# A change to a kernel

A Trainium2 kernel in raw Bass. Each change is traced through the code before it is run; then its result is given, and at the end why.

## The inputs

From the reference program:

~~~python
kernel_name = 'mk_recurrent_d1_jaxref_r4_3ddf59'
~~~

The reference program's inputs, by name, type and shape:

~~~text
L0_attn_hidden_states: float32 [4, 1024, 256]
L0_attn_attn_norm_w: float32 [256]
L0_attn_Wq: float32 [256, 1024]
L0_attn_Wk: float32 [256, 1024]
L0_attn_Wv: float32 [256, 1024]
L0_attn_Wo: float32 [1024, 256]
L0_attn_attn_out_norm_w: float32 [128]
L0_attn_mlp_norm_w: float32 [256]
L0_attn_Wgate: float32 [256, 1024]
L0_attn_Wup: float32 [256, 1024]
L0_attn_Wdown: float32 [1024, 256]
L0_ffn_w_gate: float32 [704, 256]
L0_ffn_w_up: float32 [704, 256]
L0_ffn_w_down: float32 [256, 704]
~~~

## The kernel

This version passes the check below. Parts that the changes do not touch are left out, as marked.

~~~python
from contextlib import ExitStack
import concourse.bass as bass
from concourse import mybir
ALU = mybir.AluOpType
ACT = mybir.ActivationFunctionType
AX_X = mybir.AxisListType.X
F32 = mybir.dt.float32
F32R = mybir.dt.float32r
U32 = mybir.dt.uint32
I32 = mybir.dt.int32
P = 128
BANK = 512
QUAD = 32
QUADS = P // QUAD
# ... lines 15 to 19 left out
HI, LO = 0, 1
PRODUCTS = ((HI, HI), (HI, LO), (LO, HI))
# ... lines 22 to 42 left out
def build(nc, x, attn_w, Wq, Wk, Wv, Wo, out_w, mlp_w, Wgate, Wup, Wdown, w_gate, w_up, w_down, out):
    batches, tokens, D = x.shape
    HD = Wq.shape[1]
    H = HD // P
    KD = D // P
# ... lines 48 to 50 left out
    T4 = -(-N4 // P)
    N4P = T4 * P
    HALF4 = N4 // 2
    G4 = N4 // FP4_GROUP
    CH = BANK // P
    TB = CH * P
    HALVES = tokens // TB
    BLOCKS = batches * HALVES
    STEPS = HALVES * H
    assert HALVES == 2 and H == 8 and CH == 4 and KD == 2 and FT == 2 * CH
    ROW = D + 1
    GX = D // FP4_GROUP
    WCOLS = KD * HD
    NET4 = N4 * D
    PIECE4 = NET4 // (HALVES * P)
    assert batches == 4 and PIECE4 * HALVES * P == NET4 and PIECE4 % FP4_GROUP == 0 and PIECE4 <= CH * D
    PIECE = INTER // batches
# ... lines 68 to 72 left out
    kept_xq = nc.dram_tensor("kept_xq", (BLOCKS, P, CH, D), F32).ap()
# ... lines 74 to 77 left out
    with ctx:
        def sb(name, shape, dt):
            return ctx.enter_context(nc.sbuf_tensor(name, shape, dt))
        def sem(name):
            return ctx.enter_context(nc.semaphore(name))
# ... lines 83 to 95 left out
        wdown4 = r_o[:, 0:2 * T4 * D].rearrange("p (a f n) -> p a f n", a=2, f=T4)
# ... lines 97 to 103 left out
        hqT = hid_r.cut(2, T4, P)
# ... lines 105 to 114 left out
        x_in = one.cut(CH, D)
        v_sb = one.cut(2, CH, BANK)
        xn = one.cut(2, CH, D)
        h_sb = one.cut(CH, D)
# ... lines 119 to 123 left out
        attn = one.cut(CH, P)
# ... lines 125 to 128 left out
        x2 = one.cut(CH, ROW)
# ... lines 130 to 132 left out
        v_at = CH * D
# ... lines 134 to 139 left out
        small = one.cut(12, CH)
        xq_new = one.cut(CH * D)
# ... lines 142 to 144 left out
        grid = h_sb.rearrange("p c d -> p (c d)")
        leaving = one.cut(QUADS, 2, CH * QUAD)
        arriving = r_gate4[:, 0:2 * TB].bitcast(F32).rearrange("p (a i x) -> p a i x", a=QUADS, i=2)
        gu_piece = xq_new[:, 0:2 * PIECE].rearrange("p (i n) -> p i n", i=2)
        k_perm, o_perm = (leaving[:, :, i, :].rearrange("p a (c e) -> p c a e", c=CH) for i in range(2))
        k_landed, o_landed = (arriving[:, :, i, :].rearrange("p a (c e) -> p c a e", c=CH) for i in range(2))
        o_plain = leaving[:, :, 1, :]
        assert CH == QUADS
        two = Arena(work, WORK)
        raw_gate4, raw_up4 = (two.cut(T4, D) for _ in range(2))
        xq = two.cut(CH, D)
        x2a = two.cut(CH, ROW)
        raw_down4 = [two.cut(N4P)]
        two.at = v_at + 2 * CH * BANK + CH * D
# ... lines 159 to 163 left out
        xb = two.cut(CH, D)
        res = two.cut(CH, D)
        h2 = two.cut(CH, D)
        g4 = two.cut(CH, D)
# ... lines 168 to 173 left out
        assert two.at <= 2 * T4 * D and v_at + 2 * CH * BANK + CH * D >= 2 * T4 * D + CH * (D + ROW) + N4P
        ps = ctx.enter_context(nc.psum_tensor("ps", [P, 8, BANK], F32))
# ... lines 176 to 180 left out
                    a, b = b, a
                done = pe.matmul(out_ap, a, b, start=first and n == 0, stop=last and n == 2,
                                 skip_group_check=skip)
            return done
        B_Q, B_K, B_V, B_SCORE, B_STATE, B_O, B_Y = 0, 1, 2, 3, 4, 5, 6
        B_TURN = B_V
# ... lines 187 to 192 stand in the diff
        w_parts = [(1, 0, FIRST), (0, 0, FIRST), (2, 0, BANK), (1, FIRST, HD), (0, FIRST, HD), (3, 0, D), (2, BANK, HD)]
        projections = ((Wq, wq), (Wk, wk), (Wv, wv), (Wo, wo))
        w_loaded = [sem(f"weight_part{i}_loaded") for i in range(len(w_parts))]
        w_hi, w_ready = sem("weight_hi_done"), sem("weight_ready")
        gu_loaded, gu_hi, gu_ready = sem("wgate_up_loaded"), sem("wgate_up_hi"), sem("wgate_up_ready")
# ... lines 198 to 204 stand in the diff
        q_done, q_ready = sem("q_done"), sem("q_ready")
        k_done, k_ready = sem("k_done"), sem("k_ready")
        v_done, v_ready = sem("v_done"), sem("v_ready")
        k_perm_ready, k_tok_ready = sem("k_perm_ready"), sem("k_tok_ready")
        leaving_clear, moved_out, moved_in = sem("leaving_clear"), sem("moved_out"), sem("moved_in")
        oT_ready, k_turned = sem("oT_ready"), sem("k_turned")
# ... lines 211 to 215 left out
        y_done, x2_summed, x2_sq_ready = sem("y_done"), sem("x2_summed"), sem("x2_sq_ready")
        x2_root_ready, x2_ready, x2_stored = sem("x2_root_ready"), sem("x2_ready"), sem("x2_stored")
        attn_cleared = sem("attn_cleared")
# ... lines 219 to 226 left out
        LNA, LNR = 0, 1
        OA, OR, OS, RO = 2, 3, 4, 5
        XA, XR, XS = 6, 7, 8
        HR = 9
# ... lines 231 to 234 left out
        B_GATE, B_UP, B_MLP, B_GATE4, B_UP4, B_TURN4, B_OUT4 = 0, 1, 2, 4, 5, 6, 7
# ... lines 236 to 246 left out
        h4_turned, hq_hi, hqT_ready = sem("h4_turned"), sem("hq_hi"), sem("hqT_ready")
        out4_done, g4_ready = sem("out4_done"), sem("g4_ready")
# ... lines 249 to 252 left out
        TURN_BANKS = (B_GATE4, B_UP4, B_GATE, B_UP)
        FIRST4 = min(T4, CH)
        FULL4, REST4 = N4 // P, N4 % P
        assert REST4 * 2 == P
        FIRST_TURN_BANKS = (B_TURN, B_O, B_Y, B_Y + 1)
        DOWN4_BANKS = (B_Q, B_Y)
        W4_BANKS = (B_Q, B_SCORE)
        def turned4(i, k):
            bank = (W4_BANKS if i < 2 else DOWN4_BANKS)[k]
            both = ps[:, bank:bank + 2, :].rearrange("p a b -> p (a b)")
            return both[:, 0:N4] if i < 2 else both[:, 0:N4P].rearrange("p (f n) -> p f n", n=P)
        def split4(i, part, k):
            return (wgate4, wup4)[i][:, part, k, :] if i < 2 else wdown4[:, part, :, k * P:(k + 1) * P]
        with nc.Block() as block:
            @block.sync
            def _(sp):
                sp.dma_start(x_in, x_blocks[0]).then_inc(x_loaded, 16)
                for i, (n, c0, c1) in enumerate(w_parts):
                    w = projections[n][0].rearrange("(k p) n -> p k n", p=P)
                    sp.dma_start(raw_w[n][:, :, c0:c1], w[:, :, c0:c1]).then_inc(w_loaded[i], 16)
# ... lines 273 to 277 left out
                sp.wait_ge(xn_ready, 1)
                sp.dma_start(x_in, x_blocks[1]).then_inc(x_loaded, 16)
                def exchange(value, o=None, turned_o=None, again=True):
                    if not again:
                        sp.wait_ge(leaving_clear, 1)
# ... lines 283 to 288 left out
                    if o is not None:
                        sp.wait_ge(o_norm_ready, o)
                        sp.sem_inc(passed_sp, 1)
                    sp.dma_start(moved.rearrange("b p x -> p b x"), leaving.rearrange("p b i x -> p b (i x)"))\
                      .then_inc(moved_out, 16)
                    if again:
                        sp.wait_ge(k_tok_ready, value - 1)
                        sp.sem_inc(passed_sp, 1)
                    if turned_o is not None:
# ... lines 298 to 304 left out
                def attention_transfers(b, j, first, final):
# ... lines 306 to 308 left out
                    if not (final and j >= STEPS - LAG):
                        exchange(t0 + j + 2, t0 + j if not first or j else None,
                                 t0 + j - 1 if not first or j >= LAG else None)
# ... lines 312 to 315 left out
                        sp.sem_inc(passed_sp, 1)
                        for i, w in enumerate((Wgate, Wup)):
                            sp.dma_start(gu_piece[:, i, :], w[s * P:(s + 1) * P, bass.ds(b * PIECE, PIECE)])\
                              .then_inc(gu_loaded, 16)
                    if h == 2 and not first and not final:
                        sp.wait_ge(piece_ready, n)
# ... lines 322 to 327 stand in the diff
                        sp.wait_ge(xn_ready, n + 2)
                        sp.sem_inc(passed_sp, 1)
                        sp.dma_start(x_in, x_blocks[n + 2]).then_inc(x_loaded, 16)
                    if h == 4:
                        sp.wait_ge(x2_ready, n + 1)
                        sp.sem_inc(passed_sp, 1)
                        sp.dma_start(kept[(n + BLOCKS - 1) % BLOCKS], x2).then_inc(x2_stored, 16)
# ... lines 335 to 338 left out
                    if final and j == STEPS - CH + 1:
                        sp.wait_ge(piece_stored, 16 * (BLOCKS - HALVES) + 16)
                        sp.wait_ge(o_done, b * STEPS + STEPS - CH)
                        for i, raw in enumerate((raw_gate4, raw_up4)):
                            w = quant4[i * NET4:(i + 1) * NET4].rearrange("(r d) -> r d", d=D)
                            sp.dma_start(raw[:, 0:FULL4, :], w[0:FULL4 * P].rearrange("(k p) n -> p k n", p=P))\
                              .then_inc(w4_loaded[i], 16)
                            sp.dma_start(raw[0:REST4, FULL4, :], w[FULL4 * P:N4]).then_inc(w4_loaded[i], 16)
# ... lines 347 to 354 stand in the diff
                        attention_transfers(b + 1, j, False, False)
                for j in range(ROLL, STEPS):
                    attention_transfers(batches - 1, j, False, True)
                for k in range(D // P):
                    rows = quant4[2 * NET4 + k * P * N4:2 * NET4 + (k + 1) * P * N4].rearrange("(p n) -> p n", n=N4)
                    sp.dma_start(raw_down4[k][:, 0:N4], rows).then_inc(down4_loaded, 16)
# ... lines 361 to 364 left out
                sp.wait_ge(o_done, batches * STEPS)
# ... lines 366 to 371 left out
                sp.dma_start(kept[BLOCKS - 1], x2).then_inc(x2_stored, 16)
# ... lines 373 to 380 left out
                with sp.Fori(0, BLOCKS - 1) as n:
# ... lines 382 to 395 left out
            def _(pool):
                pool.memset(ident[:, :], 0.0).then_inc(s_const, 1)
                pool.memset(causal[:, :, :], 1.0).then_inc(s_const, 1)
                pool.memset(eps[:, :], EPS).then_inc(s_const, 1)
                pool.memset(leaving[:, :, 1, :], 0.0).then_inc(leaving_clear, 1)
                pool.wait_ge(s_const, 3)
                pool.affine_select(out=ident[:, :], in_=ident[:, :], compare_op=ALU.not_equal, fill=1.0,
# ... lines 403 to 417 stand in the diff
                pool.memset(raw_up4[REST4:P, FULL4, :], 0.0).then_inc(pads_clear, 1)
                pool.wait_ge(wdown_hi, 1)
                pool.tensor_tensor(wdown[:, LO, :, :], raw_wdown, wdown[:, HI, :, :].bitcast(F32),
                                   ALU.subtract).then_inc(wdown_ready, 1)
                pool.sem_inc(product_ready, 1)
                with pool.Fori(0, BLOCKS - 1) as n:
                    pool.wait_ge(sum_read, n + 2)
                    for c in range(CH):
                        pool.wait_ge(g4_ready, n * CH + c + 2)
                        pool.sem_inc(passed_pool, 1)
                        pool.tensor_tensor(res[:, c, :], res[:, c, :], g4[:, c, :], ALU.mult).then_inc(product_ready, 1)
# ... lines 429 to 435 left out
            def _(pe):
                def turn_h(k):
                    for c in range(CH):
                        done = pe.transpose(ps[:, H_BANKS[k], c * P:(c + 1) * P], h_sb[:, c, k * P:(k + 1) * P],
                                            ident[:, :])
                    done.then_inc(h_turned, 1)
                def project(w, bank, h, parity, done_sem, first=False):
                    for k in range(KD):
                        if first:
                            pe.wait_ge(hT_ready, k + 1)
                        done = split_product(pe, ps[:, bank, :], lambda a: w[:, a, k, h * P:(h + 1) * P],
                                             lambda a: hT[:, parity, a, k, :], "weight stationary",
                                             k == 0, k == KD - 1)
                    done.then_inc(done_sem, 1)
                def values(half, c, parity, bank=B_V):
                    for k in range(KD):
                        done = split_product(pe, ps[:, bank, :], lambda a: wv[:, a, k, half * BANK:(half + 1) * BANK],
                                             lambda a: hT[:, parity, a, k, c * P:(c + 1) * P],
# ... lines 454 to 460 left out
                def out_projection(h, value):
                    pe.wait_ge(onT_ready, value)
                    for c in range(CH):
                        done = split_product(pe, ps[:, B_Y + c // 2, (c % 2) * D:(c % 2 + 1) * D],
                                             lambda a: wo[:, a, h, :], lambda a: onT[:, a, c * P:(c + 1) * P],
                                             "activation stationary", h == 0 and c % 2 == 0,
# ... lines 467 to 472 stand in the diff
                turn_h(1)
                pe.wait_ge(w_ready, 1)
                project(wk, B_K, 0, 0, k_done, first=True)
                pe.wait_ge(w_ready, 2)
                project(wq, B_Q, 0, 0, q_done)
                pe.wait_ge(w_ready, 3)
                for c in range(CH):
                    values(0, c, 0, FIRST_V_BANKS[c])
                pe.wait_ge(w_ready, len(w_parts))
# ... lines 482 to 507 left out
                def attend(b, j, first, final):
# ... lines 509 to 512 left out
                    pe.wait_ge(k_tok_ready, t0 + j + 1)
# ... lines 514 to 519 left out
                    if h == CH - 1 and ahead:
                        pe.wait_ge(h_ready, n0 + s + 2)
# ... lines 522 to 528 left out
                    for c in range(CH):
                        pe.matmul(ps[:, B_O, c * P:(c + 1) * P], attn[:, c, :], v_sb[:, half, c, hv:hv + P],
                                  start=c == 0, stop=s == 0 and c == 0, skip_group_check=True)
                    for c in range(0 if s else 1, CH):
                        before = carry[:, h, :] if c == 0 else state[:, c - 1, :]
                        if c:
                            pe.wait_ge(state_ready, b * UPDATES + updates_before(j) + c)
                        done = pe.matmul(ps[:, B_O, c * P:(c + 1) * P], qT[:, j % 2, c * P:(c + 1) * P], before,
                                         start=False, stop=True, skip_group_check=True)
                    done.then_inc(o_done, 1)
                    if not first or j >= LAG:
                        if (j - LAG) % H == 0:
                            pe.wait_ge(x2_summed, n0 + s + 1)
                        out_projection((j - LAG) % H, t0 + j - 1)
                    if final and j > PLAIN:
                        turn_o(t0 + j)
                for j in range(ROLL):
# ... lines 546 to 552 stand in the diff
                            score_and_project(b, j + 1, False)
                    for j in range(ROLL):
                        score_and_project(b + 1, j, False)
                        attend(b + 1, j, False, False)
                    score_and_project(b + 1, ROLL, False)
                for j in range(ROLL, STEPS):
                    if j > ROLL:
                        score_and_project(batches - 1, j, True)
                    attend(batches - 1, j, False, True)
# ... lines 562 to 567 left out
                def swiglu(w, bank, f, done_sem):
                    for k in range(KD):
                        done = split_product(pe, ps[:, bank, :], lambda a: w[:, a, k, f * P:(f + 1) * P],
                                             lambda a: h2T[:, a, k, :], "weight stationary", k == 0, k == KD - 1)
                    done.then_inc(done_sem, 1)
                def gate_up(n, f):
# ... lines 574 to 577 left out
                    swiglu(wgate, B_GATE, f, gate_done)
# ... lines 579 to 581 left out
                def down(n, f):
# ... lines 583 to 586 left out
                    for c in range(CH):
                        done = split_product(pe, ps[:, B_MLP + c // 2, (c % 2) * D:(c % 2 + 1) * D],
# ... lines 589 to 593 left out
                def gate_up4(n, c, halves=(0, 1)):
                    for e in halves:
                        m = 2 * c + e
                        for w, bank, read, done_sem in ((wgate4, B_GATE4, s_gate4_ready, gate4_done),
# ... lines 598 to 600 left out
                            elif w is wgate4:
                                pe.wait_ge(xT_ready, n * TURNS + KD)
                            for k in range(KD):
                                done = split_product(pe, ps[:, bank, 0:HALF4],
# ... lines 605 to 608 left out
                def turn4(n, c):
                    pe.wait_ge(h4_quantized, n * CH + c + 1)
                    for f in range(T4):
                        if f == FIRST4:
                            pe.wait_ge(g4_ready, n * CH + c + 1)
                        bank = B_TURN4 if f < FIRST4 else B_OUT4
                        done = pe.transpose(ps[:, bank, (f % CH) * P:(f % CH + 1) * P],
                                            h4[:, c % 2, f * P:(f + 1) * P], ident[:, :])
                        if f == FIRST4 - 1 or f == T4 - 1:
                            done.then_inc(h4_turned, 1)
                def down4(n, c):
                    pe.wait_ge(hqT_ready, (n * CH + c) * 2 + 2)
                    for f in range(FULL4):
                        split_product(pe, ps[:, B_OUT4, 0:D], lambda a: wdown4[:, a, f, :],
                                      lambda a: hqT[:, a, f, :], "activation stationary", f == 0, False)
                    for a in (HI, LO):
# ... lines 625 to 630 stand in the diff
                                            ident[:, :])
                    done.then_inc(w4_turned, 1)
                pe.wait_ge(w4_loaded[0], 32)
                pe.wait_ge(pads_clear, 2)
                pe.wait_ge(attn_ready, batches * STEPS)
                pe.wait_ge(state_ready, batches * UPDATES)
                for k in range(KD):
                    turn_weights4(lambda f: raw_gate4[:, f, k * P:(k + 1) * P], k, W4_BANKS[k])
                out_projection(H - 2, batches * STEPS - 1)
                turn_o(batches * STEPS)
# ... lines 641 to 644 left out
                out_projection(H - 1, batches * STEPS)
# ... lines 646 to 651 left out
                pe.wait_ge(x2_summed, BLOCKS + 1)
# ... lines 653 to 661 left out
                def networks(n, final):
                    for c in range(CH):
# ... lines 664 to 677 left out
                        if c:
                            down4(n, c - 1)
                    if not final:
                        pe.wait_ge(h2_ready, n + 2)
                        pe.wait_ge(s_gate_ready, n * FT + FT)
                        turn_activations(KD)
                        pe.wait_ge(hm_ready, n * FT + FT)
                        turn_activations(KD + 1)
                    down(n, FT - 1)
# ... lines 687 to 693 stand in the diff
            @block.scalar
            def _(act):
# ... lines 696 to 702 stand in the diff
                def turned_hi(k, parity, value):
                    act.wait_ge(h_turned, value)
                    act.activation(hT[:, parity, HI, k, :], ps[:, H_BANKS[k], :], ACT.Copy,
                                   scale=nw_attn[:, k:k + 1]).then_inc(hT_hi, 1)
                def ln_sqrt(value):
                    act.wait_ge(ln_arg_ready, value)
                    act.activation(small[:, LNR, :], small[:, LNA, :], ACT.Sqrt).then_inc(ln_root_ready, 1)
                def copy_q(value, slot):
                    act.wait_ge(q_done, value)
                    act.activation(qT[:, slot, :], ps[:, B_Q, :], ACT.Copy).then_inc(q_ready, 1)
                def copy_k(value):
                    act.wait_ge(k_done, value)
                    act.activation(kT, ps[:, B_K, :], ACT.Copy).then_inc(k_ready, 1)
                def permute_k():
                    act.activation(k_perm,
                                   ps[:, B_K, :].rearrange("p (c b t) -> p c b t", b=QUADS, t=QUAD), ACT.Copy)\
                       .then_inc(k_perm_ready, 1)
                def copy_v(value, half, c, bank=B_V):
                    act.wait_ge(v_done, value)
                    act.activation(v_sb[:, half, c, :], ps[:, bank, :], ACT.Copy).then_inc(v_ready, 1)
                def o_hi(value):
                    act.wait_ge(oT_ready, value)
                    act.activation(onT[:, HI, :], oT.rearrange("p c n -> p (c n)"), ACT.Copy).then_inc(onT_hi, 1)
                def last_o_hi(value):
                    act.wait_ge(o_turned, value)
                    act.activation(onT[:, HI, :], ps[:, B_TURN, :], ACT.Copy).then_inc(onT_hi, 1)
                def o_root(value):
                    act.wait_ge(o_done, value)
                    for c in range(CH):
                        done = act.activation(squares[:, c, :], ps[:, B_O, c * P:(c + 1) * P], ACT.Square,
                                              accum_out=small[:, OS, c:c + 1])
                    done.then_inc(o_sq_ready, 1)
                    act.wait_ge(o_sq_ready, value)
                    act.activation(small[:, OR, :], small[:, OS, :], ACT.Sqrt, scale=1.0 / P, bias=eps[:, 0:1])\
                       .then_inc(o_root_ready, 1)
                def x2_root(value):
                    act.wait_ge(x2_summed, value)
                    for c in range(CH):
                        done = act.activation(squares16[:, c, :], x2[:, c, 0:D], ACT.Square,
                                              accum_out=small[:, XS, c:c + 1])
                    done.then_inc(x2_sq_ready, 1)
                    act.wait_ge(x2_sq_ready, value)
                    act.activation(small[:, XR, :], small[:, XS, :], ACT.Sqrt, scale=1.0 / D, bias=eps[:, 0:1])\
                       .then_inc(x2_root_ready, 1)
                def weight_hi(i):
                    n, c0, c1 = w_parts[i]
                    act.wait_ge(w_loaded[i], 16)
                    scale = nw_out[:, 0:1] if n == 3 else 1.0
                    act.activation(projections[n][1][:, HI, :, c0:c1], raw_w[n][:, :, c0:c1], ACT.Copy, scale=scale)\
                       .then_inc(w_hi, 1)
                def wgate_up_hi(b, s):
                    act.wait_ge(gu_loaded, 32 * (b * HALVES + s) + 32)
                    act.sem_inc(passed_act, 1)
                    act.activation(r_gate_up[:, HI, :, s, bass.ds(b * PIECE, PIECE)], gu_piece, ACT.Copy)\
                       .then_inc(gu_hi, 1)
                act.wait_ge(s_const, 5)
                act.activation(warm[:, :], eps[:, :], ACT.Sqrt)
                ln_sqrt(1)
# ... lines 761 to 769 stand in the diff
                copy_k(1)
                permute_k()
                for i in range(4, len(w_parts)):
                    weight_hi(i)
                copy_q(1, 0)
                act.wait_ge(w_ready, 5)
                for c in range(CH):
                    copy_v(c + 1, 0, c, FIRST_V_BANKS[c])
                def attention(b, j, first, final):
# ... lines 779 to 782 left out
                    if final and last:
                        act.wait_ge(k_turned, 1)
                        act.wait_ge(ds_done, t0 + j)
                        act.activation(k_tok, chunks(ps[:, B_K, :]), ACT.Copy).then_inc(k_tok_ready, 1)
                        last_o_hi(1)
                    else:
                        copy_k(t0 + j + 2)
                        if not (final and j == STEPS - LAG):
# ... lines 791 to 793 left out
                    if (not first or j >= LAG) and not (final and last):
# ... lines 795 to 804 left out
                    if final and last:
                        last_o_hi(LAG)
                    o_root(t0 + j + 1)
                    if h < 2 and ahead:
                        ln_sqrt((n0 + s) * 2 + 2 + h + 1)
                    if h == 2 and ahead:
# ... lines 811 to 817 stand in the diff
                        attention(b + 1, j, False, False)
                for j in range(ROLL, STEPS):
                    attention(batches - 1, j, False, True)
                def activations_hi(r, value, banks=TURN_BANKS):
                    act.wait_ge(x_turned, value)
                    to, scale = (xqT, 1.0) if r < KD else (h2T, nw_mlp[:, r % KD:r % KD + 1])
                    act.activation(to[:, HI, r % KD, :], ps[:, banks[r], :], ACT.Copy, scale=scale)\
                       .then_inc(xT_hi, 1)
                def rms_normed(value):
                    act.wait_ge(xa_loaded, 16 * value)
                    for c in range(CH):
                        done = act.activation(h2[:, c, :], x2a[:, c, 0:D], ACT.Copy, scale=x2a[:, c, D:D + 1])
                    done.then_inc(h2_ready, 1)
                def silu4(n, c, halves=(0, 1)):
                    for e in halves:
                        act.wait_ge(gate4_done, n * 2 * CH + 2 * c + e + 1)
                        act.activation(s_gate4[:, e, :], ps[:, B_GATE4, 0:HALF4], ACT.Silu).then_inc(s_gate4_ready, 1)
                def mlp(n, f):
                    act.wait_ge(gate_done, n * FT + f + 1)
                    act.activation(s_gate, ps[:, B_GATE, :], ACT.Silu).then_inc(s_gate_ready, 1)
                    act.wait_ge(hm_ready, n * FT + f + 1)
                    act.activation(hmT[:, f % 2, HI, :], hm, ACT.Copy).then_inc(hm_hi, 1)
                def hq(n, c):
                    for i, (bank, f0, f1) in enumerate(((B_TURN4, 0, FIRST4), (B_OUT4, FIRST4, T4))):
                        act.wait_ge(h4_turned, (n * CH + c) * 2 + i + 1)
# ... lines 843 to 851 stand in the diff
                act.sem_inc(g4_ready, 1)
                for k in range(KD):
                    weights4_hi(0, k)
                last_o_hi(LAG + 1)
                for k in range(KD):
                    weights4_hi(1, k)
                activations_hi(0, 1, FIRST_TURN_BANKS)
                activations_hi(1, 2, FIRST_TURN_BANKS)
                for k in range(D // P):
# ... lines 861 to 867 left out
                act.activation(wdown[:, HI, :, :], raw_wdown, ACT.Copy).then_inc(wdown_hi, 1)
                def networks(n, final):
                    for c in range(CH):
# ... lines 871 to 881 left out
                        if c:
                            if c == 1:
                                act.wait_ge(product_ready, n * CH + 1)
                            gate_out(n, c - 1)
                    if not final:
                        for r in range(KD, TURNS):
                            activations_hi(r, (n + 1) * TURNS + r + 1)
# ... lines 889 to 895 stand in the diff
            @block.vector
            def _(dve):
                def settled(ins, mine):
                    ins.then_inc(dve1, 1)
                    dve.wait_ge(dve1, mine.next())
                def inverse_root(arg, rt, to, mine):
                    y, u = small[:, YY, :], small[:, TMP, :]
                    settled(dve.reciprocal(y, small[:, rt, :]), mine)
                    settled(dve.tensor_tensor(u, y, y, ALU.mult), mine)
                    settled(dve.scalar_tensor_tensor(u, u, -0.5, small[:, arg, :], ALU.mult, ALU.mult), mine)
                    settled(dve.scalar_tensor_tensor(to, u, 1.5, y, ALU.add, ALU.mult), mine)
                def ln_stats(parity, loaded, mine):
                    dve.wait_ge(x_loaded, loaded)
# ... lines 909 to 913 left out
                    for c in range(CH):
                        done = dve.bn_aggr(mv[:, parity, c, :], stats[:, c, :])
                    settled(done, mine)
                    dve.tensor_scalar(small[:, LNA, :], mv[:, parity, :, 1], EPS, None, ALU.add)\
                       .then_inc(ln_arg_ready, 1)
                def ln_second(parity, value, mine):
                    dve.wait_ge(ln_root_ready, value)
                    inverse_root(LNA, LNR, rstd[:, parity, :], mine)
                    u = small[:, TMP, :]
# ... lines 923 to 932 stand in the diff
                    inverse_root(LNA, LNR, small[:, HR, :], mine)
                    dve.wait_ge(xn_ready, xn_value)
                    dve.sem_inc(rr_ready, 1)
                def turned_lo(k, parity, value):
                    dve.wait_ge(hT_hi, value)
                    dve.scalar_tensor_tensor(hT[:, parity, LO, k, :], ps[:, H_BANKS[k], :], nw_attn[:, k:k + 1],
                                             hT[:, parity, HI, k, :].bitcast(F32), ALU.mult, ALU.subtract)\
                       .then_inc(hT_ready, 1)
                def o_lo(value):
                    dve.wait_ge(onT_hi, value)
                    dve.sem_inc(passed, 1)
                    dve.tensor_tensor(onT[:, LO, :], oT.rearrange("p c n -> p (c n)"), onT[:, HI, :].bitcast(F32),
                                      ALU.subtract).then_inc(onT_ready, 1)
                def last_o_lo(value):
                    dve.wait_ge(onT_hi, value)
                    dve.tensor_tensor(onT[:, LO, :], ps[:, B_TURN, :], onT[:, HI, :].bitcast(F32), ALU.subtract)\
                       .then_inc(onT_ready, 1)
                def residual(parity, value):
                    dve.wait_ge(y_done, value)
                    dve.wait_ge(x2_stored, value * 16)
                    dve.tensor_tensor(x2[:, :, 0:D], ps[:, B_Y:B_Y + 2, :].rearrange("p a (c d) -> p (a c) d", d=D),
                                      xn[:, parity, :, :], ALU.add).then_inc(x2_summed, 1)
                def x2_factor(value, mine):
                    dve.wait_ge(x2_root_ready, value)
                    settled(dve.tensor_scalar(small[:, XA, :], small[:, XS, :], 1.0 / D, EPS, ALU.mult, ALU.add), mine)
                    inverse_root(XA, XR, x2[:, :, D], mine)
                    dve.sem_inc(x2_ready, 1)
                def weight_lo(i):
                    n, c0, c1 = w_parts[i]
                    dve.wait_ge(w_hi, i + 1)
                    hi, lo = (projections[n][1][:, part, :, c0:c1] for part in (HI, LO))
                    if n == 3:
                        done = dve.scalar_tensor_tensor(lo, raw_w[n][:, :, c0:c1], nw_out[:, 0:1], hi.bitcast(F32),
                                                        ALU.mult, ALU.subtract)
                    else:
                        done = dve.tensor_tensor(lo, raw_w[n][:, :, c0:c1], hi.bitcast(F32), ALU.subtract)
                    done.then_inc(w_ready, 1)
                def wgate_up_lo(b, s):
                    dve.wait_ge(gu_hi, b * HALVES + s + 1)
                    dve.sem_inc(passed, 1)
                    hi, lo = (r_gate_up[:, part, :, s, bass.ds(b * PIECE, PIECE)] for part in (HI, LO))
# ... lines 974 to 978 left out
                def fp4_scales(data, to, scale, mine):
                    m, s_, r = (scale[:, i, :] for i in range(3))
# ... lines 981 to 989 left out
                    settled(dve.tensor_tensor(data, data, g, ALU.add), mine)
                def fp4_round(data, scale, mine):
                    settled(dve.tensor_tensor(data, data, grid[:, 0:data.shape[1]], ALU.subtract), mine)
                    return dve.tensor_tensor(groups_of(data), groups_of(data), wide(scale[:, 1, :]), ALU.mult)
                before = Tally(0)
                dve.sem_inc(xq_stored, 16)
# ... lines 996 to 1009 stand in the diff
                    dve.transpose(k_tok.rearrange("p c (a d) -> p c a d", a=QUADS), k_landed).then_inc(k_tok_ready, 1)
                def turn_o():
                    dve.transpose(oT.rearrange("p c (a d) -> p c a d", a=QUADS), o_landed).then_inc(oT_ready, 1)
                for i in range(3, len(w_parts)):
                    weight_lo(i)
                dve.wait_ge(attn_cleared, 1)
                dve.wait_ge(s_const, 5)
                def attention(b, j, first, final, mine):
# ... lines 1018 to 1023 left out
                    dve.copy_predicated(attn, causal[:, :, :].bitcast(I32).to_broadcast([P, CH, P]),
                                        ps[:, B_SCORE, :].rearrange("p (c n) -> p c n", c=CH)).then_inc(attn_ready, 1)
                    if not (final and j == STEPS - 1):
                        turn_k(t0 + j + 1)
                        if not first or j >= LAG:
# ... lines 1029 to 1037 left out
                    elif not first or j >= LAG:
# ... lines 1039 to 1041 left out
                    for c in range(updates(j)):
                        to = state[:, c, :] if c < CH - 1 else carry[:, h, :]
                        share = ps[:, B_STATE, c * P:(c + 1) * P]
                        if last is None:
# ... lines 1046 to 1065 left out
                    if h == 2 and ahead:
                        normalize(1 - s)
                        rms_factor(2 * n + 4, n + 2, mine)
# ... lines 1069 to 1071 left out
                    if h == CH:
                        dve.wait_ge(xq_stored, 16 * n + 16)
                        fp4_scales(xn[:, s, :, :].rearrange("p c d -> p (c d)"), xq_new, x_scale, mine)
# ... lines 1075 to 1086 left out
                    settled(dve.tensor_scalar(small[:, OA, :], small[:, OS, :], 1.0 / P, EPS, ALU.mult, ALU.add), mine)
                    dve.wait_ge(o_root_ready, t0 + j + 1)
                    inverse_root(OA, OR, small[:, RO, :], mine)
                    factor = small[:, RO, :]
                    if final and j >= PLAIN:
# ... lines 1092 to 1095 left out
                        dve.tensor_tensor(o_plain, ps[:, B_O, :].rearrange("p (c n) -> p c n", c=CH),
                                          factor.rearrange("p (c n) -> p c n", n=1).to_broadcast([P, CH, P]),
                                          ALU.mult).then_inc(o_norm_ready, 1)
                    else:
                        dve.wait_ge(moved_out, 16 * (t0 + j + 2))
                        dve.sem_inc(passed, 1)
                        dve.tensor_tensor(o_perm, ps[:, B_O, :].rearrange("p (c a d) -> p c a d", c=CH, a=QUADS),
                                          factor.rearrange("p (c a d) -> p c a d", a=1, d=1)
# ... lines 1104 to 1110 stand in the diff
                    for j in range(ROLL):
                        attention(b + 1, j, False, False, mine)
                    assert mine.n == DVE_LOOP, mine.n
                last_batch = Tally((batches - 1) * DVE_LOOP + before.base + before.n)
                for j in range(ROLL, STEPS):
                    attention(batches - 1, j, False, True, last_batch)
# ... lines 1117 to 1140 left out
                def activations_lo(r, value, banks=TURN_BANKS):
                    dve.wait_ge(xT_hi, value)
                    bank, k = ps[:, banks[r], :], r % KD
                    if r < KD:
                        done = dve.tensor_tensor(xqT[:, LO, k, :], bank, xqT[:, HI, k, :].bitcast(F32), ALU.subtract)
                    else:
                        done = dve.scalar_tensor_tensor(h2T[:, LO, k, :], bank, nw_mlp[:, k:k + 1],
                                                        h2T[:, HI, k, :].bitcast(F32), ALU.mult, ALU.subtract)
# ... lines 1149 to 1153 left out
                def mlp_lo(n, f):
                    dve.wait_ge(hm_hi, n * FT + f + 1)
                    dve.tensor_tensor(hmT[:, f % 2, LO, :], hm, hmT[:, f % 2, HI, :].bitcast(F32), ALU.subtract)\
# ... lines 1157 to 1163 left out
                def hq_lo(n, c):
                    for i, (bank, f0, f1) in enumerate(((B_TURN4, 0, FIRST4), (B_OUT4, FIRST4, T4))):
                        dve.wait_ge(hq_hi, (n * CH + c) * 2 + i + 1)
                        dve.tensor_tensor(hqT[:, LO, f0:f1, :],
                                          ps[:, bank, 0:(f1 - f0) * P].rearrange("p (f n) -> p f n", n=P),
                                          hqT[:, HI, f0:f1, :].bitcast(F32), ALU.subtract).then_inc(hqT_ready, 1)
                def weights4_lo(i, k):
                    dve.wait_ge(w4_hi, i * KD + k + 1)
                    hi, lo, raw = split4(i, HI, k), split4(i, LO, k), turned4(i, k)
# ... lines 1173 to 1176 left out
                    dve.tensor_tensor(lo[:, 0:FULL4, :], raw[:, 0:FULL4, :], hi[:, 0:FULL4, :].bitcast(F32), ALU.subtract)
                    dve.tensor_copy(lo[low, FULL4, :], hi[low, FULL4, :].bitcast(F32))
                    dve.tensor_scalar(lo[high, FULL4, :], ident[high, :], 0.0, None, ALU.mult)
                    dve.tensor_tensor(hi[high, FULL4, :], raw[high, FULL4, :], hi[high, FULL4, :].bitcast(F32),
# ... lines 1181 to 1185 left out
                last_o_lo(batches * STEPS)
# ... lines 1187 to 1191 left out
                for k in range(D // P):
                    weights4_lo(2, k)
                dve.wait_ge(xa_loaded, 16)
                for c in range(CH):
                    done = dve.tensor_scalar(h2[:, c, :], x2a[:, c, 0:D], x2a[:, c, D:D + 1], None, ALU.mult)
# ... lines 1197 to 1203 left out
                def networks(n, final):
                    mine = Tally(n * DVE_BLOCK)
                    for c in range(CH):
# ... lines 1207 to 1214 left out
                        if c:
                            hq_lo(n, c - 1)
# ... lines 1217 to 1223 left out
                        if c == 0:
                            product4(n, 1, 0)
                        quantize_subtract(data, mine)
                        quantize_done(c, mine)
                        if c == 0:
                            product4(n, 1, 1)
# ... lines 1230 to 1242 stand in the diff
                        dve.wait_ge(sum_read, n + 2)
                        for c in range(CH):
                            dve.wait_ge(g4_ready, n * CH + c + 2)
                            settled2(dve.tensor_tensor(res[:, c, :], res[:, c, :], g4[:, c, :], ALU.mult), mine)
                            done = dve.tensor_tensor(res[:, c, :], res[:, c, :], xb[:, c, :], ALU.add)
                            if c >= CH - 2:
                                done.then_inc(res_ready, 1)
                    assert final or mine.n == DVE_BLOCK, mine.n
                with dve.Fori(0, BLOCKS - 1) as n:
# ... lines 1252 to 1272 left out
~~~

## The check

Each version is built for the chip and then run in the instruction-level simulator with its race detector on. The run must end, and the outputs must be finite and agree with the reference within bounds. A version can fail by a data race, a semaphore race, a deadlock, NaN or inf, wrong values, a read of memory that it has not written, or a refusal by the build. The simulator fills memory that was never written with NaN and refuses most reads of bytes that still belong to an earlier tile.

## Change 1, to the kernel above

~~~diff
--- before.py
+++ after.py
@@ -187,6 +187,7 @@
         H_BANKS = (B_K, B_SCORE)
         LAG, ROLL = 2, 3
         PLAIN = STEPS - LAG - 1
+        WARM = 6
         FIRST_V_BANKS = (B_O, B_STATE, B_TURN, B_Y)
         s_nw = sem("norm_weights_loaded")
         FIRST = 2 * P
@@ -198,7 +199,7 @@
         raw4_gathered = sem("raw4_gathered")
         piece_loaded, piece_ready, piece_stored = sem("piece_loaded"), sem("piece_ready"), sem("piece_stored")
         xq_ready, xq_stored = sem("xq_ready"), sem("xq_stored")
-        x_loaded, xn_ready = sem("x_loaded"), sem("xn_ready")
+        x_loaded, xn_ready, first_xn = sem("x_loaded"), sem("xn_ready"), sem("first_xn_chunks")
         ln_arg_ready, ln_root_ready, rr_ready = sem("ln_arg_ready"), sem("ln_root_ready"), sem("rms_factor_ready")
         h_ready, h_turned = sem("h_ready"), sem("h_turned")
         hT_hi, hT_ready = sem("hT_hi"), sem("hT_ready")
@@ -322,6 +323,8 @@
                         sp.sem_inc(passed_sp, 1)
                         sp.dma_start(pieces_quant4[n - 1], w4_piece).then_inc(piece_stored, 16)
                     if h == 3 and not final:
+                        if n == 0:
+                            sp.wait_ge(raw4_gathered, 48)
                         sp.wait_ge(piece_stored, 16 * n + 16)
                         sp.sem_inc(passed_sp, 1)
                         sp.dma_start(w4_piece, pieces_raw4[n]).then_inc(piece_loaded, 16)
@@ -347,8 +350,7 @@
                 exchange(1, again=False)
                 for j in range(ROLL):
                     attention_transfers(0, j, True, False)
-                sp.wait_ge(raw4_gathered, 48)
-                with sp.Fori(0, batches - 1) as b:
+                for b in range(batches - 1):
                     for j in range(ROLL, STEPS):
                         attention_transfers(b, j, False, False)
                     for j in range(ROLL):
@@ -403,15 +405,15 @@
                                    base=0, pattern=[[-1, P]], channel_multiplier=1).then_inc(s_const, 1)
                 pool.affine_select(out=causal[:, :, :], in_=causal[:, :, :], compare_op=ALU.is_ge, fill=0.0,
                                    base=0, pattern=[[0, 1], [1, P]], channel_multiplier=-1).then_inc(s_const, 1)
-                pool.wait_ge(w_loaded[len(w_parts) - 1], 16)
+                pool.wait_ge(w_ready, len(w_parts))
+                pool.memset(attn, 0.0).then_inc(attn_cleared, 1)
+                pool.wait_ge(attn_cleared, 1)
+                pool.memset(x2, 0.0).then_inc(x2_summed, 1)
+                pool.wait_ge(k_tok_ready, LAG)
                 for i, w in enumerate((w_gate, w_up, w_down)):
                     pool.dma_start(raw4[i * NET4:(i + 1) * NET4].rearrange("(a b) -> a b", b=w.shape[1]), w)\
                         .then_inc(raw4_gathered, 16)
                 pool.sem_inc(piece_stored, 16)
-                pool.wait_ge(w_ready, len(w_parts))
-                pool.memset(attn, 0.0).then_inc(attn_cleared, 1)
-                pool.wait_ge(attn_cleared, 1)
-                pool.memset(x2, 0.0).then_inc(x2_summed, 1)
                 pool.wait_ge(o_done, batches * STEPS - CH)
                 pool.memset(raw_gate4[REST4:P, FULL4, :], 0.0).then_inc(pads_clear, 1)
                 pool.wait_ge(pads_clear, 1)
@@ -467,6 +469,9 @@
                                              h == H - 1, skip=True)
                     if h == H - 1:
                         done.then_inc(y_done, 1)
+                pe.wait_ge(leaving_clear, 1)
+                for i in range(WARM):
+                    pe.matmul(ps[:, B_O, :], leaving[:, 0, 1, :], leaving[:, :, 1, :], start=True, stop=True)
                 pe.wait_ge(s_const, 5)
                 pe.wait_ge(h_ready, 1)
                 turn_h(0)
@@ -546,7 +551,7 @@
                     score_and_project(0, j, False)
                     attend(0, j, True, False)
                 score_and_project(0, ROLL, False)
-                with pe.Fori(0, batches - 1) as b:
+                for b in range(batches - 1):
                     for j in range(ROLL, STEPS):
                         attend(b, j, False, False)
                         if j < STEPS - 1:
@@ -625,6 +630,20 @@
                         done = pe.matmul(ps[:, B_OUT4, 0:D], hqT[:, a, FULL4, :], wdown4[:, a, FULL4, :],
                                          start=False, stop=a == LO)
                     done.then_inc(out4_done, 1)
+                def last_down4(n, c):
+                    for f in range(T4):
+                        if f in (0, FIRST4):
+                            pe.wait_ge(hq_hi, (n * CH + c) * 2 + (1 if f == 0 else 2))
+                        parts = (HI, LO) if f < FULL4 else (HI,)
+                        for a in parts:
+                            pe.matmul(ps[:, B_GATE, 0:D], hqT[:, HI, f, :], wdown4[:, a, f, :],
+                                      start=f == 0 and a == HI, stop=False)
+                    for f in range(T4):
+                        if f in (0, FIRST4):
+                            pe.wait_ge(hqT_ready, (n * CH + c) * 2 + (1 if f == 0 else 2))
+                        done = pe.matmul(ps[:, B_GATE, 0:D], hqT[:, LO, f, :], wdown4[:, HI if f < FULL4 else LO, f, :],
+                                         start=False, stop=f == T4 - 1)
+                    done.then_inc(out4_done, 1)
                 def turn_weights4(rows_of, k, bank):
                     for f in range(T4):
                         done = pe.transpose(ps[:, bank + f // CH, (f % CH) * P:(f % CH + 1) * P], rows_of(f),
@@ -687,7 +706,9 @@
                     turn4(n, CH - 1)
                     if not final:
                         gate_up4(n + 1, 0)
-                    down4(n, CH - 1)
+                        down4(n, CH - 1)
+                    else:
+                        last_down4(n, CH - 1)
                 with pe.Fori(0, BLOCKS - 1) as n:
                     networks(n, False)
                 networks(BLOCKS - 1, True)
@@ -696,7 +717,7 @@
                 def chunks(t):
                     return t.rearrange("p (c n) -> p c n", c=CH)
                 def normed_h(parity, value):
-                    act.wait_ge(rr_ready, value)
+                    act.wait_ge(rr_ready, value - 1)
                     for c in range(CH):
                         done = act.activation(h_sb[:, c, :], xn[:, parity, c, :], ACT.Copy, scale=small[:, HR, c:c + 1])
                     done.then_inc(h_ready, 1)
@@ -761,9 +782,15 @@
                 weight_hi(0)
                 weight_hi(1)
                 ln_sqrt(2)
+                for c in range(CH):
+                    if c < CH - 1:
+                        act.wait_ge(first_xn, c + 1)
+                    else:
+                        act.wait_ge(xn_ready, 1)
+                    done = act.activation(h_sb[:, c, :], xn[:, 0, c, :], ACT.Copy, scale=small[:, HR, c:c + 1])
+                done.then_inc(h_ready, 1)
                 weight_hi(2)
                 act.wait_ge(s_nw, 48)
-                normed_h(0, 1)
                 turned_hi(0, 0, 1)
                 turned_hi(1, 0, 2)
                 weight_hi(3)
@@ -811,7 +838,7 @@
                         normed_h(1 - s, n0 + s + 2)
                 for j in range(ROLL):
                     attention(0, j, True, False)
-                with act.Fori(0, batches - 1) as b:
+                for b in range(batches - 1):
                     for j in range(ROLL, STEPS):
                         attention(b, j, False, False)
                     for j in range(ROLL):
@@ -843,9 +870,9 @@
                         act.activation(hqT[:, HI, f0:f1, :],
                                        ps[:, bank, 0:(f1 - f0) * P].rearrange("p (f n) -> p f n", n=P), ACT.Copy)\
                            .then_inc(hq_hi, 1)
-                def gate_out(n, c):
+                def gate_out(n, c, bank=B_OUT4):
                     act.wait_ge(out4_done, n * CH + c + 1)
-                    act.activation(g4[:, c, :], ps[:, B_OUT4, 0:D], ACT.Silu).then_inc(g4_ready, 1)
+                    act.activation(g4[:, c, :], ps[:, bank, 0:D], ACT.Silu).then_inc(g4_ready, 1)
                 def weights4_hi(i, k):
                     act.wait_ge(w4_turned, i * KD + k + 1)
                     act.activation(split4(i, HI, k), turned4(i, k), ACT.Copy).then_inc(w4_hi, 1)
@@ -889,7 +916,7 @@
                     hq(n, CH - 1)
                     if not final:
                         silu4(n + 1, 0)
-                    gate_out(n, CH - 1)
+                    gate_out(n, CH - 1, B_GATE if final else B_OUT4)
                 with act.Fori(0, BLOCKS - 1) as n:
                     networks(n, False)
                 networks(BLOCKS - 1, True)
@@ -923,10 +950,12 @@
                     settled(dve.tensor_tensor(u, rstd[:, parity, :], rstd[:, parity, :], ALU.mult), mine)
                     settled(dve.tensor_tensor(u, u, mv[:, parity, :, 1], ALU.mult), mine)
                     dve.tensor_scalar(small[:, LNA, :], u, EPS, None, ALU.add).then_inc(ln_arg_ready, 1)
-                def normalize(parity):
+                def normalize(parity, chunk_done=None):
                     for c in range(CH):
                         done = dve.tensor_scalar(xn[:, parity, c, :], x_in[:, c, :], mv[:, parity, c, 0:1],
                                                  rstd[:, parity, c:c + 1], ALU.subtract, ALU.mult)
+                        if chunk_done is not None and c < CH - 1:
+                            done.then_inc(chunk_done, 1)
                     done.then_inc(xn_ready, 1)
                 def rms_factor(value, xn_value, mine):
                     dve.wait_ge(ln_root_ready, value)
@@ -996,14 +1025,15 @@
                 ln_stats(0, 16, before)
                 dve.sem_inc(gu_ready, 1)
                 ln_second(0, 1, before)
-                normalize(0)
-                rms_factor(2, 1, before)
+                dve.wait_ge(ln_root_ready, 2)
+                inverse_root(LNA, LNR, small[:, HR, :], before)
+                normalize(0, first_xn)
                 weight_lo(0)
                 weight_lo(1)
-                weight_lo(2)
                 dve.wait_ge(s_nw, 48)
                 turned_lo(0, 0, 1)
                 turned_lo(1, 0, 2)
+                weight_lo(2)
                 def turn_k(value):
                     dve.wait_ge(moved_in, 16 * QUADS * value)
                     dve.sem_inc(passed, 1)
@@ -1104,7 +1134,7 @@
                                           .to_broadcast([P, CH, QUADS, QUAD]), ALU.mult).then_inc(o_norm_ready, 1)
                 for j in range(ROLL):
                     attention(0, j, True, False, before)
-                with dve.Fori(0, batches - 1) as b:
+                for b in range(batches - 1):
                     mine = Tally(b * DVE_LOOP + before.base + before.n)
                     for j in range(ROLL, STEPS):
                         attention(b, j, False, False, mine)
@@ -1230,13 +1260,15 @@
                     if not final:
                         for r in range(KD, TURNS):
                             activations_lo(r, (n + 1) * TURNS + r + 1)
+                    if final:
+                        hq_lo(n, CH - 1)
                     dve.wait_ge(mlp_done, n + 1)
                     dve.wait_ge(xb_loaded, 32 * n + 32)
                     dve.wait_ge(out_stored, 16 * n + 16)
                     dve.tensor_tensor(res, ps[:, B_MLP:B_MLP + 2, :].rearrange("p a (c d) -> p (a c) d", d=D),
                                       x2b[:, :, 0:D], ALU.add).then_inc(sum_read, 1)
-                    hq_lo(n, CH - 1)
                     if not final:
+                        hq_lo(n, CH - 1)
                         product4(n + 1, 0, 0)
                         product4(n + 1, 0, 1)
                     else:
~~~

### Trace

1. Hunks in order.
- `WARM = 6`, and a new semaphore `first_xn`.
- SP: `raw4_gathered, 48` moves from before the loop into `h == 3`, under `if n == 0`.
- SP, PE, ACT, DVE: the attention `Fori` becomes a Python `for` of 3 trips.
- Pool: `w_loaded` wait removed; the `attn` and `x2` memsets go first, then `k_tok_ready, LAG`, then the gathers and the `piece_stored` increment.
- PE: 6 warm matmuls from `leaving` into `B_O`; new `last_down4` into `B_GATE`, called in the final block.
- ACT: `normed_h` waits one less; first `h_sb` done in chunks; `gate_out` takes a bank.
- DVE: prologue reordered; `hq_lo` moved ahead of `mlp_done` in the final block.

2. `rr_ready`. The prologue no longer calls `rms_factor(2, 1, before)`, so its increment is gone. Does every waiter follow? The printed waiter is `normed_h`, now `rr_ready, value - 1`. Its first call in attention has value n0+s+2 = 2 and waits for 1, which `rms_factor(4, 2, mine)` at n=0, h=2 supplies. In general the increment at n is number n+1, matching n+2-1. The counts agree.

3. Chunked first `h_sb`. DVE waits `ln_root_ready, 2`, runs `inverse_root` into `small[:, HR, :]`, whose last instruction goes through `settled`, and only then normalizes. Chunks 0 to 2 raise `first_xn` to 1, 2, 3; chunk 3 raises `xn_ready` to 1. ACT waits 1, 2, 3, then `xn_ready, 1`. Each ACT read of `xn[:, 0, c, :]` follows that chunk's completion and, through the same increment, HR. DVE's next chunk writes other bytes. The `dve1` tally is unchanged: the same four settled instructions run on `before`.

4. Could the prologue reorder lock? ACT: `weight_hi(0)`, `weight_hi(1)`, `ln_sqrt(2)`, h chunks, `weight_hi(2)`, `turned_hi`. DVE: normalize, `weight_lo(0)`, `weight_lo(1)`, `turned_lo(0)`, `turned_lo(1)`, `weight_lo(2)`. PE: `turn_h(0)`, `turn_h(1)`, `w_ready` 1, key projection on `hT_ready` 1 and 2, `w_ready` 2, query, `w_ready` 3, values. `turned_lo` needs `hT_hi`, which needs `h_turned`, which needs `h_ready` only. `w_ready` still rises in part order 0, 1, 2, then 3 onward from the loop. No cycle. HR is rewritten only in attention at h=2, after `turned_lo` has waited for ACT's later `hT_hi`, and ScalarE is strict FIFO by the Trainium skill's TensorE page.

5. Warm matmuls. Stationary `leaving[:, 0, 1, :]` is [128,128] F32; moving `leaving[:, :, 1, :]` is 4 x 128 = 512 columns; output is one 2 KiB bank, the limit that the Trainium skill's PSUM page gives. Both operands lie in `leaving[:, :, 1, :]`, zeroed by Pool with `leaving_clear`, and PE waits for 1. No half-0 byte is read. Does anyone else hold `B_O`? The next writer is `values(0, 0, 0, B_O)` on PE, in order; the first reader is `copy_v` after `v_done`. `o_perm` overwrites half 1 only after `o_done`, from much later matmuls, and matmuls complete in program order. The moving view is three-dimensional against a flat output; counts match at 512, and the Trainium skill does not say more of the builder's shape test. That remains a small doubt.

6. Pool order. Before the gathers it waits for `k_tok_ready` 2. DVE supplies 1 and 2 through `turn_k(1)` and `turn_k(2)` at j=0, fed by `exchange(1)` and `exchange(2)`. Does either depend on the gathers? `attn_cleared` and `x2_summed` now precede them, so DVE's start needs nothing later. SP meets `raw4_gathered, 48` first at b=0, j=3, after exchange 2 was issued. `piece_stored` 16 at n=0 comes from Pool's increment after the gathers are issued. No cycle. The dropped `w_loaded` wait is covered by `w_ready` 7, since ACT's `weight_hi(6)` waits on that load.

7. Is `raw4` read before j=3? Pieces are loaded at `h == 3 and not final`; the three `first` steps have h 0 to 2. So n=0 comes exactly at b=0, j=3, with n a Python integer. Later piece loads follow it on SP. The definition of n lies in lines left out, but `pieces_quant4[n - 1]` and `kept[(n + BLOCKS - 1) % BLOCKS]` fit block numbers from 0.

8. Unrolled loops. Trips b=0, 1, 2 on all four engines; each runs j=3..15 of b and j=0..2 of b+1. Last trip: n=5 loads `x_blocks[7]`, in range for 8 blocks. Waits are absolute values, such as `16 * QUADS * value`, and are equal to the old ones. `bass.ds(b * PIECE, PIECE)` receives integers. `Tally(b * DVE_LOOP + ...)` and its assertion see the same count per trip. The semaphore total cannot be formed; one name is added.

9. `last_down4` arithmetic. For f < FULL4 it takes HI·HI, HI·LO and later LO·HI, which are `PRODUCTS`. For f = FULL4 the old code pairs a with a: HI·HI and LO·LO. The new one uses HI·HI in the first pass and `LO if f >= FULL4` in the second: the same packed products. Start is set once at f=0, HI; stop at the last f. No second group opens in the bank.

10. Its waits at n=7, c=3: `hq_hi` 63 and 64, `hqT_ready` 63 and 64. These equal ACT's and DVE's counts, (31)*2+1 and +2. HI reads follow ACT's writes; LO reads follow DVE's. PE starts writing before `hq_lo` has read `B_TURN4` and `B_OUT4`; does that collide? The output is `B_GATE`, bank 0, against banks 6 and 7. No.

11. Is `B_GATE` free? Its last reader is ACT's silu for f=7. `s_gate` feeds `hm`, whose HI and LO copies feed `down(n, FT - 1)`, issued on PE before `turn4` and `last_down4`. The waits inside `down` are left out, but the product needs them. `turn_activations` does not run in the final block. ACT reads with `B_GATE` after `out4_done` 32.

12. DVE final order. `hq_lo` waits `hq_hi`, from ACT, from `h4_turned`, from PE's `turn4(n, CH - 1)`. That turn waits `g4_ready` 32: the initial increment plus 31, the last being `gate_out(n, 2)` inside ACT's loop, before `hq`. PE reaches it after `down`, whose `mlp_lo` feeds already preceded the old `mlp_done` wait on DVE. So nothing else waits on the delayed `sum_read`: Pool's loop needs it only to 8, and the final block's waiter for the delayed increment is DVE itself, later. It closes.

13. Weighing: no fault survives. The riskiest new access is PE's write of `B_GATE` in `last_down4`, closed by the preceding `down(n, FT - 1)`. What remains is the warm matmul's operand shape and hidden lines. A pass is expected.

Verdict before the run: it passes the check (chance of passing: 84 in 100).

### Result

The version passed the check. It also gave the right result on a Trainium2 chip.

## Why change 1 passed

A near version failed with a data race:

~~~text
PsumBankConflict: PSUM bank conflict (core 0): PE WRITE(ps) and the earlier Activation READ(ps) both use PSUM bank 7, partitions 0-31, and nothing orders them: the earlier instruction is Activation instruction #1119 and engine PE is only synchronized with Activation instructions through #1118.
Prior Instruction I-7830 : ACT Activation wait:S[h4_turned]>=64 out=[dt.float32r@r_v_set+2560:[[4096, 128], [1, 256]]] in=[dt.float32@ps_set+3584:[[4096, 128], [1, 256]], 0, 1, 0] func=ActivationFunctionType.Copy  update:S[hq_hi]++1
[cut]
~~~

From that version to this one:

~~~diff
--- before.py
+++ after.py
@@ -637,10 +637,10 @@
                         parts = (HI, LO) if f < FULL4 else (HI,)
                         for a in parts:
-                            pe.matmul(ps[:, B_OUT4, 0:D], hqT[:, HI, f, :], wdown4[:, a, f, :],
+                            pe.matmul(ps[:, B_GATE, 0:D], hqT[:, HI, f, :], wdown4[:, a, f, :],
                                       start=f == 0 and a == HI, stop=False)
                     for f in range(T4):
                         if f in (0, FIRST4):
                             pe.wait_ge(hqT_ready, (n * CH + c) * 2 + (1 if f == 0 else 2))
-                        done = pe.matmul(ps[:, B_OUT4, 0:D], hqT[:, LO, f, :], wdown4[:, HI if f < FULL4 else LO, f, :],
+                        done = pe.matmul(ps[:, B_GATE, 0:D], hqT[:, LO, f, :], wdown4[:, HI if f < FULL4 else LO, f, :],
                                          start=False, stop=f == T4 - 1)
                     done.then_inc(out4_done, 1)
@@ -871,7 +871,7 @@
                                        ps[:, bank, 0:(f1 - f0) * P].rearrange("p (f n) -> p f n", n=P), ACT.Copy)\
                            .then_inc(hq_hi, 1)
-                def gate_out(n, c):
+                def gate_out(n, c, bank=B_OUT4):
                     act.wait_ge(out4_done, n * CH + c + 1)
-                    act.activation(g4[:, c, :], ps[:, B_OUT4, 0:D], ACT.Silu).then_inc(g4_ready, 1)
+                    act.activation(g4[:, c, :], ps[:, bank, 0:D], ACT.Silu).then_inc(g4_ready, 1)
                 def weights4_hi(i, k):
                     act.wait_ge(w4_turned, i * KD + k + 1)
@@ -917,5 +917,5 @@
                     if not final:
                         silu4(n + 1, 0)
-                    gate_out(n, CH - 1)
+                    gate_out(n, CH - 1, B_GATE if final else B_OUT4)
                 with act.Fori(0, BLOCKS - 1) as n:
                     networks(n, False)
~~~

The easiest place to break is `last_down4`. Unlike `down4`, which waits for both `hqT_ready` increments before its first matmul, it starts after `hq_hi` reaches (7*4+3)*2+1 = 63. By then only the first `hq` copy, from `B_TURN4`, is sure to be done. The second may still be reading `B_OUT4`, bank 7, and DVE's `hq_lo` reads both banks later.

The near version wrote its output to `ps[:, B_OUT4, 0:D]`. The message names the earlier party: the Activation copy after `h4_turned` 64, reading at offset 3584 = 7*512, which raises `hq_hi`. PE was synchronized only through #1118, likely the `B_TURN4` copy, so PE's write to bank 7 was unordered with #1119. The differing lines move the output to `B_GATE`, bank 0, and `gate_out` with it. In the kernel before the change, `pe.wait_ge(hqT_ready, (n * CH + c) * 2 + 2)` protected bank 7, because that count follows both copies and both subtractions.

Bank 0's last gate data is read by `mlp`'s Silu, whose result feeds `down(n, FT - 1)`, earlier on PE. `down`'s own waits are left out.

The deciding rule is in the message and in the Trainium skill's PSUM page: two engines on one bank and quadrant must be ordered. The near version on a chip: not run.

The trace in hindsight. The forecast was right. Step 10 decided it: early writes in bank 0, "against banks 6 and 7". It asked only about `hq_lo`; the near version's message names ACT's own second `hq` copy.

Step 6 is false in "`turn_k(1)` and `turn_k(2)` at j=0": the call is `turn_k(t0 + j + 1)`, so value 2 comes at j=1. Its conclusion stands.

Step 4 is false in "which needs `h_ready` only": PE also waits for `leaving_clear` 1 and `s_const` 5 before `turn_h(0)`.

Steps 7 and 11 rested partly on left-out lines, the definition of n and the waits in `down`. The result settles step 5's doubt about the warm matmul's operand shape: the build accepted it.

To carry over. When a matmul group is started before all reads of earlier PSUM data have finished, check its output bank against every bank still being read by ScalarE or VectorE, and move the reader of the result to the same new bank.
